# A change to a kernel

A Trainium2 kernel in raw Bass. Each change is traced through the code before it is run; then its result is given, and at the end why.

## The inputs

The reference program's inputs, by name, type and shape:

~~~text
L0_attn_a_x: float32 [2, 1024, 128]
L0_attn_a_Wq: float32 [128, 128]
L0_attn_a_Wk: float32 [128, 128]
L0_attn_a_Wv: float32 [128, 128]
L0_attn_a_Wo: float32 [128, 128]
L0_attn_b_fwd_a_logit: float32 [128]
L0_attn_b_fwd_Wx: float32 [128, 128]
L0_attn_b_fwd_bx: float32 [128]
L0_attn_b_fwd_Wgx: float32 [128, 128]
L0_attn_b_fwd_bgx: float32 [128]
L0_attn_b_fwd_Wga: float32 [128, 128]
L0_attn_b_fwd_bga: float32 [128]
L0_attn_b_fwd_Wo: float32 [128, 128]
L0_attn_b_fwd_bo: float32 [128]
L0_attn_b_bwd_a_logit: float32 [128]
L0_attn_b_bwd_Wx: float32 [128, 128]
L0_attn_b_bwd_bx: float32 [128]
L0_attn_b_bwd_Wgx: float32 [128, 128]
L0_attn_b_bwd_bgx: float32 [128]
L0_attn_b_bwd_Wga: float32 [128, 128]
L0_attn_b_bwd_bga: float32 [128]
L0_attn_b_bwd_Wo: float32 [128, 128]
L0_attn_b_bwd_bo: float32 [128]
L0_attn_b_ld_W: float32 [128, 128]
L0_attn_b_ld_b: float32 [128]
L0_ffn_weight: float32 [128, 128]
L0_ffn_alpha: float32 [1]
L0_ffn_bias: float32 [128]
L1_attn_a_Wq: float32 [128, 128]
L1_attn_a_Wk: float32 [128, 128]
L1_attn_a_Wv: float32 [128, 128]
L1_attn_a_Wo: float32 [128, 128]
L1_attn_a_bo: float32 [128]
L1_attn_b_W_query: float32 [16, 128, 8]
L1_attn_b_W_key: float32 [16, 128, 8]
L1_attn_b_W_val: float32 [16, 128, 8]
L1_attn_b_W_out: float32 [16, 8, 128]
L1_ffn_Wg: float32 [128, 8]
L1_ffn_We: float32 [128, 128]
L1_ffn_be: float32 [128]
~~~

## The kernel

This version passes the check below. Parts that the changes do not touch are left out, as marked.

~~~python
from contextlib import ExitStack
import numpy as np
import concourse.bass as bass
from concourse import mybir
ALU = mybir.AluOpType
ACT = mybir.ActivationFunctionType
AX = mybir.AxisListType
F32 = mybir.dt.float32
BF16 = mybir.dt.bfloat16
F16 = mybir.dt.float16
P = 128
B, S = 2, 1024
N = B * S
NC = N // 512
NT = N // P
H, D = 16, 8
NP = 9
R = NP * D
M0 = P - 3
SCALE = float(D) ** -0.5
LN_EPS = 1e-5
DEN_EPS = 1e-8
HALF = 16
QT = P - 1 - 2 * HALF
WT = -(-S // QT)
QW = WT * QT
KW = WT * P
PADW = HALF + QW + HALF + 3
# ... lines 29 to 31 left out
UNITS = B * H
KT = S // P
VC = 3 * (D + 1)
# ... lines 35 to 42 left out
WI = {n: i for i, n in enumerate(W_NAMES)}
BI = {n: i for i, n in enumerate(B_NAMES)}
def build(nc, xT, weights, biases, wg, out, stages=8):
    with ExitStack() as ctx:
        def sb(name, shape, dt=F32):
            return ctx.enter_context(nc.sbuf_tensor(name, shape, dt))
        def sem(name):
            return ctx.enter_context(nc.semaphore(name))
        q_dram = nc.dram_tensor("q_dram", (P, 3, B * QW), BF16).ap()
        k_dram = nc.dram_tensor("k_dram", (3, P, B * KW), BF16).ap()
        bank = [ctx.enter_context(nc.psum_tensor(f"bank{i}", [P, 512], F32)) for i in range(2)]
        wide = ctx.enter_context(nc.psum_tensor("wide", [P, 6, 512], F32))
        def bk(i):
            return wide[:, i, :] if i < 6 else bank[i - 6][:, :]
# ... lines 57 to 59 left out
        xp = sb("xp", [P, B, PADW])
# ... lines 61 to 73 left out
        hmask = sb("hmask", [P, H])
        hmaskT = sb("hmaskT", [H, H, D + 1])
# ... lines 76 to 81 left out
        xwin = big[:, 0:B * KW].rearrange("p (b t k) -> p b t k", b=B, t=WT)
        kf = big[:, B * KW:2 * B * KW]
        V = sb("V", [P, B * WT, H, D + 1])
        o = 2 * B * KW
        A = big[:, o:o + B * WT * P].rearrange("p (t f) -> p t f", f=P)
        o += B * WT * P
        pt = big[:, o:o + 4 * 1056].rearrange("p (n c) -> p n c", n=4)
        aT = sq
# ... lines 90 to 98 stand in the diff
        Kf, Qf = (a[:, 0:RING_F * S].rearrange("p (n c) -> p n c", n=RING_F) for a in (Ks, Qs))
        mx = sb("mx", [P, 2, KT, 2])
        nm = sb("nm", [P, RING_W, B * WT])
        mres = sb("mres", [B * WT, 2, P])
        mp = big[0:B * WT, o + 4 * 1056:o + 4 * 1056 + RING_W * 3 * P // 2].bitcast(BF16).rearrange(
            "p (u n c) -> p u n c", u=RING_W, n=3)
        num = sb("num", [P, 2, WT, D + 1])
        den = sb("den", [P, 2, WT])
        rden = sb("rden", [P, 2, WT])
        q0f = sb("q0f", [P, B])
        q0m = sb("q0m", [P, B, H])
        s0 = big[0:H, o:o + B * WT * P].rearrange("p (b t k) -> p b t k", b=B, t=WT)
        s0s = sb("s0s", [H, B, 4])
        s0t = sb("s0t", [P, B, WT, H])
        o0 = sb("o0", [H, B, H, D + 1])
        o0s = sb("o0s", [H, B, D + 1])
        z0 = sb("z0", [H, B, H, D])
        q0x = sb("q0x", [H, B, 3])
# ... lines 117 to 131 left out
        ln_const, win_const, moe_const = sem("ln_const"), sem("win_const"), sem("moe_const")
        q0_const = sem("q0_const")
        tw = sem("tw")
        tw_sum = sem("tw_sum")
        ea_ready = sem("ea_ready")
        x_new = sem("x_new")
        ln_mean, ln_cent, ln_sq, ln_var = sem("ln_mean"), sem("ln_cent"), sem("ln_sq"), sem("ln_var")
# ... lines 139 to 152 stand in the diff
        mrow_f = [sem(f"mrow_f{i}") for i in range(RING_F)]
        st_ready = sem("st_ready")
        exp_done = sem("exp_done")
        sm_ready, sm_read = sem("sm_ready"), sem("sm_read")
        nm_ready = sem("nm_ready")
        mt_ready = sem("mt_ready")
        split_act = sem("split_act")
# ... lines 160 to 170 left out
        def w(name):
            return W[:, WI[name], :]
        def bcol(name):
            return bias[:, BI[name]:BI[name] + 1]
        def xch(t, c):
            return t[:, 512 * c:512 * c + 512]
        def xn(c):
            b, o = c // 2, HALF + 512 * (c % 2)
            return xp[:, b, o:o + 512]
        def xnt(t):
            b, o = t // KT, HALF + P * (t % KT)
# ... lines 182 to 201 stand in the diff
        G_BASE = [0, H, H + UNITS]
        nst = min(stages, 8)
        LN_MEAN, LN_STD = (0, 1, 0, 1), (2, 0, 2, 1)
        R_U, R_G = [NC, 4 * NC], [2 * NC, 5 * NC]
        R_SQ = 7 * NC
        R_OUT = R_SQ + 4 * NC
        R_GELU2 = R_OUT + NC
# ... lines 209 to 211 left out
        block = ctx.enter_context(nc.Block())
        @block.sync
        def _(sp):
            for c in range(NC):
                sp.dma_start(xch(x, c), xT[:, 512 * c:512 * c + 512]).then_inc(x_loaded, 16)
                sp.wait_ge(x_loaded, 16 * (c + 1))
            sp.dma_start(W[:, :, :], weights).then_inc(w_loaded, 16)
# ... lines 219 to 233 stand in the diff
                sp.dma_start(q[0:R, :], rows.unsqueeze(0).broadcast_to((3, 3 * D, w))).then_inc(loaded, 16)
                w = k.shape[1]
                for j in range(3):
                    rows = k_dram[j, bass.ds(h * D, D), kcols:kcols + w]
                    sp.dma_start(k[j * 24:j * 24 + 24, :],
                                 rows.unsqueeze(1).broadcast_to((D, 3, w))).then_inc(loaded, 16)
            def place_maximum(g, q, n, qt, slot, rows):
                sp.wait_ge(split_dve, 2 * g + 4)
                for i in range(3):
                    sp.dma_start(q[M0 + i:M0 + i + 1, slot, 0:n * qt], mp[0:n, slot, i, 0:qt]).then_inc(rows, 16)
            def windowed_attention():
# ... lines 245 to 252 left out
                def head(i, j, last):
                    h = i * RING_W + j
                    if not last:
                        sp.wait_ge(st_ready, B * h + B)
# ... lines 257 to 259 left out
                with sp.Fori(0, H // RING_W - 1) as i:
                    for j in range(RING_W):
                        head(i, j, False)
                for j in range(RING_W):
                    head(H // RING_W - 1, j, True)
            def full_attention(layer):
                def load(h, b, slot):
                    load_operands(Qf[:, slot, :], Kf[:, slot, :], h, b * S, b * S, aug_f[slot])
                def place(u, slot):
                    place_maximum(G_BASE[layer] + u, Qf, KT, P, slot, mrow_f[slot])
# ... lines 270 to 272 left out
                def slot(i, j, last):
# ... lines 274 to 276 left out
                    if not last:
                        sp.wait_ge(st_ready, ST_BASE[layer] + (s + 1) * KT)
                        load(i * (RING_F // B) + (RING_F + j) // B, j % B, j)
                with sp.Fori(0, UNITS // RING_F - 1) as i:
# ... lines 281 to 284 left out
            for stage in range(nst):
                if stage in (0, 4, 6):
# ... lines 287 to 289 left out
                    if layer == 0:
                        sp.wait_ge(win_const, 1)
# ... lines 292 to 294 left out
            for c in range(NC):
                sp.wait_ge(x_new, NC * (nst - 1) + c + 1)
                sp.dma_start(out[:, 512 * c:512 * c + 512], xch(x, c)).then_inc(stored, 16)
            sp.wait_ge(stored, 16 * NC)
        @block.gpsimd
        def _(pool):
# ... lines 301 to 313 left out
            step(pool.memset(xp[:, :, 0:HALF], 0.0))
            step(pool.memset(xp[:, :, HALF + S:PADW], 0.0))
            pool.drain().then_inc(ln_const, 1)
            step(pool.memset(V[:, :, :, D:D + 1], 1.0))
            step(pool.memset(Vb[:, :, :, 0, D:D + 1], 1.0))
            step(pool.memset(Vb[:, :, :, 1:3, D:D + 1], 0.0))
            step(pool.memset(hmask[:, :], 1.0))
            select(hmask[:, :], ALU.is_ge, 0.0, 0, [[-D, H]], 1)
            select(hmask[:, :], ALU.is_ge, 0.0, D - 1, [[D, H]], -1)
            step(pool.memset(hmaskT[:, :, :], 1.0))
            select(hmaskT[:, :, :], ALU.is_equal, 0.0, 0, [[-1, H], [0, D + 1]], 1)
# ... lines 325 to 332 left out
            select(maskq[:, :, 0:P - 1], ALU.is_ge, NEG, 2 * HALF, [[0, WT], [-1, P - 1]], 1)
            select(maskq[:, :, 0:P - 1], ALU.is_gt, NEG, -HALF, [[QT, WT], [1, P - 1]], 0)
            select(maskq[:, :, 0:P - 1], ALU.is_gt, NEG, S + HALF, [[-QT, WT], [-1, P - 1]], 0)
            step(pool.memset(maskk[:, :, :], 0.0))
            select(maskk[:, :, :], ALU.is_ge, NEG, 0, [[0, WT], [-1, QT]], 1)
            select(maskk[:, :, :], ALU.is_ge, NEG, 2 * HALF, [[0, WT], [1, QT]], -1)
            select(maskk[:, :, :], ALU.is_gt, NEG, -HALF, [[QT, WT], [0, QT]], 1)
            select(maskk[:, :, :], ALU.is_gt, NEG, S + HALF, [[-QT, WT], [0, QT]], -1)
# ... lines 341 to 349 left out
            def remainder(slot, n):
                pool.tensor_tensor(lo[:, slot, 0:n], pt[:, slot, 0:n], pth[:, slot, 0:n],
                                   ALU.subtract).then_inc(lo_pool, 1)
            if nst > 0:
                with pool.Fori(0, UNITS // BODY_W) as i:
                    for j in range(BODY_W):
                        pool.wait_ge(exp_done, i * BODY_W + j + 2)
                        remainder(j % 4, QW)
            for layer in (1, 2):
                if nst > 2 * layer + 2:
                    with pool.Fori(0, UNITS) as i:
                        for j in range(KT):
                            pool.wait_ge(exp_done, ST_BASE[layer] + i * KT + j + 2)
                            remainder(j % 4, LO_F)
        @block.tensor
        def _(pe):
            def mm(o, l, r, start=True, stop=True, **kw):
                return nc.tensor.matmul(o, l, r, start=start, stop=stop, **kw)
            def layernorm(k):
                def mean(c):
# ... lines 370 to 375 left out
                    mm(bk(LN_MEAN[c]), meanw[:, :], xch(x, c)).then_inc(ln_mean, 1)
                def variance(c):
# ... lines 378 to 380 left out
                    for t in range(4 * c, 4 * c + 4):
                        ins = mm(bk(3)[:, t:t + 1], sq[:, P * t:P * t + P], meanw[:, 0:1])
                    ins.then_inc(ln_var, 1)
                def spread(c):
# ... lines 385 to 387 left out
                    mm(bk(LN_STD[c]), ones[:, :], res[:, c % 2, :]).then_inc(ln_b, 1)
                if k == 6:
                    pe.wait_ge(m_act, M_ACT)
                for step, c in ((mean, 0), (mean, 1), (variance, 0), (mean, 2), (variance, 1), (spread, 0),
                                (mean, 3), (variance, 2), (spread, 1), (variance, 3), (spread, 2), (spread, 3)):
                    step(c)
            def ternary():
                pe.wait_ge(tw, 1)
                mm(bk(6)[:, 0:1], ones[:, :], ts_[:, 0:1]).then_inc(tw_sum, 1)
            def project_qkv(layer):
# ... lines 398 to 421 stand in the diff
                        cols = kf[:, b * KW + t * P:b * KW + (t + k) * P].rearrange("p (t k) -> p t k", k=P)
                        ins = mm(bk(3 * b + t // 5)[0:H, 0:k * QT].rearrange("p (t k) -> p t k", k=QT),
                                 q0m[:, b, :], cols[:, :, HALF:HALF + QT])
                    ins.then_inc(g0, 1)
                pe.wait_ge(g0a, 2)
                for b in range(B):
                    for t in range(WT):
                        ins = nc.tensor.transpose(bk(6)[:, (b * WT + t) * H:(b * WT + t + 1) * H],
                                                  s0[:, b, t, :], ident[0:H, 0:H])
                ins.then_inc(g0, 1)
                pe.wait_ge(g0v, 4)
                for b in range(B):
                    for t in range(WT):
                        ins = mm(bk(7)[0:H, 160 * b:160 * b + H * (D + 1)], s0t[:, b, t, :],
                                 V[:, b * WT + t, :, :].rearrange("p h d -> p (h d)"),
# ... lines 437 to 439 left out
                for b in range(B):
                    ins = mm(bk(6)[:, 400 + b:401 + b], z0[:, b, :, :].rearrange("p h d -> p (h d)"),
                             ones[0:H, 0:1])
                ins.then_inc(g0, 1)
            def windowed_attention():
# ... lines 445 to 447 left out
                def maxima(u, j):
                    pe.wait_ge(sm_read, u + 1)
                    k0, q0 = j % B * KW, j % B * QW
                    for t in range(0, WT, 4):
                        k = min(4, WT - t)
                        mm(bk(t // 4)[0:QT, 0:k * P], identb[0:QT, 0:QT],
                           maskq[0:QT, t:t + k, :].rearrange("p t k -> p (t k)"))
                        for y in range(t, t + k):
                            ins = mm(bk(t // 4)[0:QT, (y - t) * P:(y - t + 1) * P],
                                     Qw[0:M0, j // B, q0 + y * QT:q0 + (y + 1) * QT],
# ... lines 458 to 460 left out
                def turn(h, slot):
                    pe.wait_ge(sm_read, B * h + B + 1)
                    pe.wait_ge(split_dve, 2 * h + 1)
                    nc.tensor.transpose(bk(7)[0:B * WT, 0:QT], nm[0:QT, slot, :],
                                        ident[0:QT, 0:QT]).then_inc(mt_ready, 1)
                def scores(u, j):
                    pe.wait_ge(exp_done, u + 1)
                    k0, q0 = j % B * KW, j % B * QW
                    for t in range(0, WT, 5):
                        k = min(5, WT - t)
                        mm(bk(3 + t // 5)[:, 0:k * QT], identb[:, :],
                           maskk[:, t:t + k, :].rearrange("p t k -> p (t k)"))
                        for y in range(t, t + k):
                            ins = mm(bk(3 + t // 5)[:, (y - t) * QT:(y - t + 1) * QT],
                                     Kw[:, j // B, k0 + y * P:k0 + (y + 1) * P],
                                     Qw[:, j // B, q0 + y * QT:q0 + (y + 1) * QT],
                                     start=False, stop=True, skip_group_check=True)
                    ins.then_inc(st_ready, 1)
                def values(u, j, h, b):
                    pe.wait_ge(lo_pool, u + 1)
                    pe.wait_ge(evac, 4 * u + 1)
                    for t in range(WT):
                        v = Vb[:, b * WT + t, bass.ds(h, 1), :, :].rearrange("p h n d -> p (h n d)")
                        o = bk(6)[0:QT, t * VC:(t + 1) * VC]
                        mm(o, pth[:, j % 4, t * QT:(t + 1) * QT], v, stop=False)
                        ins = mm(o, lo[:, j % 4, t * QT:(t + 1) * QT], v, start=False)
# ... lines 487 to 491 left out
                for h in range(2):
                    turn(h, h)
                pe.wait_ge(mrow_w[0], 48)
                scores(0, 0)
                def unit(i, j, last):
# ... lines 497 to 503 left out
                    if j % B == 1 and left > 3:
                        turn(i * RING_W + (j // B + 2), (j // B + 2) % RING_W)
# ... lines 506 to 509 left out
                        maxima(u + LEAD, n % BODY_W)
                    values(u, j, i * RING_W + j // B, j % B)
                with pe.Fori(0, UNITS // BODY_W - 1) as i:
                    for j in range(BODY_W):
                        unit(i, j, False)
                for j in range(BODY_W):
                    unit(UNITS // BODY_W - 1, j, True)
# ... lines 517 to 524 stand in the diff
                        mm(bk(4 + y), Qf[0:M0, j, t * P:(t + 1) * P],
                           Kf[0:M0, j, 512 * y:512 * y + 512]).then_inc(sm_ready, 1)
                def turn(u, j):
                    pe.wait_ge(nm_ready, u0 - UNITS + u + 1)
                    pe.wait_ge(split_dve, 2 * (G_BASE[layer] + u) + 1)
                    nc.tensor.transpose(bk(7)[0:KT, 0:P], nm[:, j, 0:KT], ident[:, :]).then_inc(mt_ready, 1)
                def scores(u, j, t):
                    pe.wait_ge(exp_done, st0 + u * KT + t)
                    for y in range(2):
                        ins = mm(bk(2 * (t % 2) + y), Kf[:, j, t * P:(t + 1) * P],
                                 Qf[:, j, 512 * y:512 * y + 512])
                    ins.then_inc(st_ready, 1)
                def values(u, j, t, h, b):
                    n = st0 + u * KT + t
# ... lines 539 to 542 left out
                    v = Vb[:, b * KT + t, bass.ds(h, 1), :, :].rearrange("p h n d -> p (h n d)")
                    for y in range(KT):
                        o = bk(6)[:, y * VC:(y + 1) * VC]
                        mm(o, pth[:, t % 4, y * P:(y + 1) * P], v, start=(t == 0 and y == 0), stop=False,
                           skip_group_check=True)
                        ins = mm(o, lo[:, t % 4, y * P:(y + 1) * P], v, start=False, stop=(t == KT - 1),
                                 skip_group_check=True)
                    ins.then_inc(pv_steps, 1)
                for u in range(2):
# ... lines 552 to 558 stand in the diff
                def slot(i, j, last):
                    s = i * RING_F + j
                    nxt = not last or j + 1 < RING_F
                    smx = not last or j + 2 < RING_F
                    for t in range(KT):
                        if t < KT - 2:
                            scores(s, j, t + 2)
                        elif nxt:
                            if t == KT - 2:
                                pe.wait_ge(mrow_f[(j + 1) % RING_F], 48 * (use0 + i + 1 + (j + 1) // RING_F))
                            scores(s + 1, (j + 1) % RING_F, t + 2 - KT)
# ... lines 570 to 574 left out
                        if t == 0 and nxt:
                            turn(s + 1, (j + 1) % RING_F)
# ... lines 577 to 581 left out
            def project_out(layer):
                n0 = AT_BASE[layer]
                pe.wait_ge(evac, 4 * UNITS * (layer + 1) + 4)
                chunks = ([(b * WT + t, k, QT) for b, t, k in QCH] if layer == 0
                          else [(4 * c, 4, P) for c in range(NC)])
                for n, (t, k, q) in enumerate(chunks):
# ... lines 588 to 592 left out
                pe.wait_ge(at_out, n0 + len(chunks))
                if layer == 0:
                    pe.wait_ge(g0v, 16)
                for c in range(NC):
                    mm(bk(4 + c), w("wo%d" % layer), xch(aT, c)).then_inc(o_mm, 1)
            def ffn(k):
                pe.wait_ge(tw, 5)
                for c in range(NC):
                    pe.wait_ge(xn_ready, NC * (1 + 2 * k) + c + 1)
                    mm(bk(4 + c), tern[:, :], xn(c)).then_inc(f_mm, 1)
            def recurrent():
                pe.wait_ge(xn_ready, NC * 3)
                n = 0
                for d in range(2):
                    p = "fb"[d]
                    for c in range(NC):
# ... lines 609 to 612 left out
                        mm(bk(c), w(p + "_x"), rg[:, 0, 512 * c:512 * c + 512]).then_inc(r_pe, 1)
                    for c in range(NC):
# ... lines 615 to 618 left out
                        mm(bk(4 + 2 * (n % 2)), w(p + "_gx"), u).then_inc(r_pe, 1)
                        mm(bk(5 + 2 * (n % 2)), w(p + "_ga"), u).then_inc(r_pe, 1)
                        n += 1
                pe.wait_ge(r_dve, R_SCAN)
                for c in range(NC):
                    mm(bk(c), w("f_o"), rg[:, 1, 512 * c:512 * c + 512], stop=False)
                    mm(bk(c), w("b_o"), rg[:, 2, 512 * c:512 * c + 512], start=False).then_inc(r_pe, 1)
                for c in range(NC):
                    pe.wait_ge(r_act, R_GELU2 + c + 1)
                    mm(bk(4 + c), w("ld"), rb[:, 0, 512 * c:512 * c + 512]).then_inc(r_pe, 1)
            def moe(k):
                pe.wait_ge(xn_ready, NC * (6 + 2 * k))
                for t in range(NT):
                    ins = mm(bk(0)[:, t * E:(t + 1) * E], xnt(t), wgs[:, :])
                ins.then_inc(m_pe, 1)
                for c in range(NC):
                    mm(bk(4 + c), w("we"), xn(c)).then_inc(m_pe, 1)
                pe.wait_ge(moe_const, 1)
                pe.wait_ge(m_dve, M_DVE * k + 10)
                mm(bk(1)[:, 0:P], tri[:, :], moh[:, :]).then_inc(m_pe, 1)
                mm(bk(2)[:, 0:P], ones[:, :], moh[:, :]).then_inc(m_pe, 1)
                for c in range(NC):
                    pe.wait_ge(m_dve, M_DVE * k + 17 + c + 1)
                    mm(bk(c), ones[:, :], res[:, c % 2, :]).then_inc(m_pe, 1)
# ... lines 643 to 663 left out
        def _(act):
            def fn(o, i, f, **kw):
                return nc.scalar.activation(o, i, f, **kw)
            def layernorm(k):
                def root(c):
                    act.wait_ge(ln_var, NC * k + c + 1)
                    fn(ln_s[:, 0, 4 * c:4 * c + 4], bk(3)[:, 4 * c:4 * c + 4], ACT.Sqrt,
                       bias=epsc[:, 0:1]).then_inc(ln_std, 1)
                for c in range(NC):
                    act.wait_ge(ln_cent, NC * k + c + 1)
                    fn(xch(sq, c), xch(xc, c), ACT.Square).then_inc(ln_sq, 1)
                    if c > 0:
                        root(c - 1)
                root(NC - 1)
            def project_qkv(layer):
                if layer == 0:
                    act.wait_ge(xn_ready, NC)
# ... lines 681 to 707 stand in the diff
                    for t in range(0, WT, 5):
                        k = min(5, WT - t)
                        n = min(k * QT, S - t * QT)
                        src = bk(3 * b + t // 5)[0:H, 0:n]
                        dst = s0[:, b, t:t + k, HALF:HALF + QT] if n == k * QT else s0[:, b, t, HALF:HALF + n]
                        if n == k * QT:
                            src = src.rearrange("p (t k) -> p t k", k=QT)
                        ins = fn(dst, src, ACT.Exp, bias=s0s[:, b, 1:2], scale=SCALE)
                    ins.then_inc(g0a, 1)
            def split_part(g, rows, cols, j, step):
                o = mp[0:rows, j, step, 0:cols]
                if step == 0:
                    act.wait_ge(mt_ready, g + 1)
                    fn(o, bk(7)[0:rows, 0:cols], ACT.Copy).then_inc(split_act, 1)
                else:
                    act.wait_ge(split_dve, 2 * g + 3)
                    fn(o, mres[0:rows, j % 2, 0:cols], ACT.Copy).then_inc(split_act, 1)
            def windowed_attention():
# ... lines 726 to 730 left out
                def unit(i, j, last):
# ... lines 732 to 734 left out
                    fn(pt[:, j % 4, 0:5 * 2 * QT].rearrange("p (g c) -> p g c", g=2), wide[:, 3:5, 0:5 * QT],
                       ACT.Exp, scale=SCALE)
                    fn(pt[:, j % 4, 10 * QT:11 * QT], wide[:, 5, 0:QT], ACT.Exp, scale=SCALE).then_inc(exp_done, 1)
# ... lines 738 to 745 left out
            def full_attention(layer):
                st0, g0 = ST_BASE[layer], G_BASE[layer]
                for step in range(2):
                    split_part(g0, KT, P, 0, step)
                def unit(i, j, last):
                    s = i * RING_F + j
                    for t in range(KT):
                        n = st0 + s * KT + t
                        act.wait_ge(st_ready, n + 1)
                        act.wait_ge(pv_steps, n + 1)
                        fn(pt[:, t % 4, 0:S].rearrange("p (g c) -> p g c", g=2),
                           wide[:, 2 * (t % 2):2 * (t % 2) + 2, :], ACT.Exp, scale=SCALE).then_inc(exp_done, 1)
                        if t in (1, 3) and (not last or j + 1 < RING_F):
                            split_part(g0 + s + 1, KT, P, (j + 1) % RING_F, t // 2)
# ... lines 760 to 764 left out
            def project_out(layer):
                n0 = AT_BASE[layer]
                if layer == 0:
                    for n, (b, t, k) in enumerate(QCH):
                        act.wait_ge(at_mm, n0 + n + 1)
                        c = min(k * QT, S - t * QT)
                        fn(aT[:, b * S + t * QT:b * S + t * QT + c], bk(n % 2)[:, 0:c], ACT.Copy).then_inc(at_out, 1)
                else:
                    for c in range(NC):
                        act.wait_ge(at_mm, n0 + c + 1)
                        fn(xch(aT, c), bk(c % 2), ACT.Copy).then_inc(at_out, 1)
            def recurrent():
                def r(ins):
                    ins.then_inc(r_act, 1)
                for c in range(NC):
                    act.wait_ge(xn_ready, NC * 2 + c + 1)
                    r(fn(rg[:, 0, 512 * c:512 * c + 512], xn(c), ACT.Gelu_apprx_tanh))
                fn(eas[:, 0:1], bcol("f_a"), ACT.Sigmoid).then_inc(ea_ready, 1)
                fn(eas[:, 1:2], bcol("b_a"), ACT.Sigmoid).then_inc(ea_ready, 1)
                for d in range(2):
                    p = "fb"[d]
                    for c in range(NC):
                        act.wait_ge(r_pe, 3 * NC * d + c + 1)
                        r(fn(rg[:, 1 + d, 512 * c:512 * c + 512], bk(c), ACT.Identity, bias=bcol(p + "_bx")))
                    for c in range(NC):
                        k = 2 * ((NC * d + c) % 2)
                        act.wait_ge(r_pe, 3 * NC * d + NC + 2 * c + 2)
                        r(fn(rb[:, 0, 512 * (NC * d + c):512 * (NC * d + c) + 512], bk(4 + k), ACT.Sigmoid, bias=bcol(p + "_bgx")))
                        r(fn(rb[:, 1, 512 * (NC * d + c):512 * (NC * d + c) + 512], bk(5 + k), ACT.Sigmoid, bias=bcol(p + "_bga")))
                for d in range(2):
                    for c in range(NC):
                        at = 512 * (NC * d + c)
                        act.wait_ge(r_dve, 2 * (NC * d + c) + 1)
                        r(fn(rc[:, at:at + 512], rb[:, 1, at:at + 512], ACT.Square))
                        act.wait_ge(r_act, R_SQ + 2 * (NC * d + c) + 1)
                        r(fn(rc[:, at:at + 512], rc[:, at:at + 512], ACT.Sqrt, scale=-1.0, bias=ones[:, 0:1]))
                for c in range(NC):
                    act.wait_ge(r_pe, 6 * NC + c + 1)
                    act.wait_ge(r_dve, R_HB)
                    r(fn(rg[:, 0, 512 * c:512 * c + 512], bk(c), ACT.Identity, scale=0.5, bias=eas[:, 3:4]))
                for c in range(NC):
                    act.wait_ge(r_dve, R_HB + c + 1)
                    r(fn(rb[:, 0, 512 * c:512 * c + 512], rg[:, 0, 512 * c:512 * c + 512], ACT.Gelu_apprx_tanh))
            def moe(k):
                act.wait_ge(m_dve, M_DVE * k + 2)
                fn(me[:, :, :], me[:, :, :], ACT.Exp).then_inc(m_act, 1)
                for c in range(NC):
                    act.wait_ge(m_pe, M_PE * k + 7 + c + 1)
                    fn(xch(mgb, c), bk(c), ACT.Copy).then_inc(m_act, 1)
# ... lines 814 to 830 left out
        def _(dve):
            def tt(o, a, b, op):
                return nc.vector.tensor_tensor(o, a, b, op)
            def spread(y, column):
                return tt(diag[:, y, :, :], ident[:, :].unsqueeze(1).broadcast_to((P, 4, P)),
                          column.unsqueeze(2).broadcast_to((P, 4, P)), ALU.mult)
            def layernorm(k):
                def centre(c):
                    dve.wait_ge(ln_mean, NC * k + c + 1)
                    tt(xch(xc, c), xch(x, c), bk(LN_MEAN[c]), ALU.subtract).then_inc(ln_cent, 1)
# ... lines 841 to 848 left out
                def normalise(c):
                    dve.wait_ge(ln_b, NC * k + c + 1)
                    tt(xn(c), xch(xc, c), bk(LN_STD[c]), ALU.mult).then_inc(xn_ready, 1)
# ... lines 852 to 854 left out
            def ternary():
# ... lines 856 to 865 left out
                                        ALU.mult).then_inc(tw, 1)
                dve.wait_ge(tw, 4)
                tt(tern[:, :], tg[:, 0, :], tg[:, 1, :], ALU.subtract).then_inc(tw, 1)
            def project_qkv(layer):
                if layer == 0:
                    for b in range(B):
                        dve.wait_ge(xn_ready, NC)
# ... lines 873 to 894 stand in the diff
                ins.then_inc(g0v, 1)
                for b in range(B):
                    dve.wait_ge(g0, b + 1)
                    for t in range(0, WT, 5):
                        c = min(5 * QT, S - t * QT)
                        ins = nc.vector.tensor_reduce(q0x[:, b, t // 5:t // 5 + 1],
                                                      bk(3 * b + t // 5)[0:H, 0:c], AX.X, ALU.max)
                    ins.then_inc(q0_max, 1)
                    dve.wait_ge(q0_max, 1 + 2 * b)
                    nc.vector.tensor_reduce(s0s[:, b, 0:1], q0x[:, b, :], AX.X, ALU.max).then_inc(q0_max, 1)
                    dve.wait_ge(q0_max, 2 + 2 * b)
                    nc.vector.tensor_scalar(s0s[:, b, 1:2], s0s[:, b, 0:1], -SCALE, None, ALU.mult).then_inc(g0v, 1)
                dve.wait_ge(g0, 3)
                nc.vector.tensor_copy(s0t[:, :, :, :].rearrange("p b t h -> p (b t h)"),
                                      bk(6)[:, 0:B * WT * H]).then_inc(g0v, 1)
                dve.wait_ge(g0, 4)
                k = 4
                for b in range(B):
                    tt(o0[:, b, :, :], bk(7)[0:H, 160 * b:160 * b + H * (D + 1)].rearrange("p (h d) -> p h d", h=H),
# ... lines 914 to 918 left out
                    nc.vector.reciprocal(s0s[:, b, 2:3], o0s[:, b, D:D + 1]).then_inc(g0v, 1)
                    dve.wait_ge(g0v, k + 3)
                    nc.vector.tensor_scalar(o0s[:, b, 0:D], o0s[:, b, 0:D], s0s[:, b, 2:3], None,
                                            ALU.mult).then_inc(g0v, 1)
                    dve.wait_ge(g0v, k + 4)
                    tt(z0[:, b, :, :], hmaskT[:, :, 0:D], o0s[:, b, 0:D].unsqueeze(1).broadcast_to((H, H, D)),
# ... lines 925 to 928 left out
            def split_maximum(g, rows, cols, j, step):
                src, o, r = bk(7)[0:rows, 0:cols], mp[0:rows, j, :, 0:cols], mres[0:rows, j % 2, 0:cols]
                if step == 0:
                    dve.wait_ge(split_act, 2 * g + 1)
                    tt(r, src, o[:, 0, :], ALU.subtract).then_inc(split_dve, 1)
                else:
                    dve.wait_ge(split_act, 2 * g + 2)
                    tt(o[:, 2, :], r, o[:, 1, :], ALU.subtract).then_inc(split_dve, 1)
            def remainder(slot, a, b):
                tt(lo[:, slot, a:b], pt[:, slot, a:b], pth[:, slot, a:b], ALU.subtract).then_inc(lo_dve, 1)
            def divide(g, q, tiles, t0, h, eps, y, step):
                n, d = num[0:q, y, 0:tiles, :], den[0:q, y, 0:tiles]
                src = bk(6)[0:q, 0:tiles * VC].rearrange("p (t n d) -> p t d n", t=tiles, d=D + 1)
                if step == 0:
                    nc.vector.tensor_reduce(n, src, AX.X, ALU.add).then_inc(evac, 1)
                elif step == 1:
                    dve.wait_ge(evac, 4 * g + 5)
                    nc.vector.tensor_scalar(d, n[:, :, D], eps, None, ALU.add).then_inc(evac, 1)
                elif step == 2:
                    dve.wait_ge(evac, 4 * g + 6)
                    nc.vector.reciprocal(rden[0:q, y, 0:tiles], d).then_inc(evac, 1)
                else:
                    dve.wait_ge(evac, 4 * g + 7)
                    tt(A[0:q, t0:t0 + tiles, bass.ds(h * D, D)], n[:, :, 0:D],
                       rden[0:q, y, 0:tiles].unsqueeze(2).broadcast_to((q, tiles, D)), ALU.mult).then_inc(evac, 1)
            def windowed_attention():
# ... lines 955 to 966 left out
                for h in range(2):
                    for step in range(2):
                        split_maximum(h, B * WT, QT, h, step)
                def unit(i, j, last):
# ... lines 971 to 979 left out
                    if j % B == 1 and left > 3:
                        split_maximum(i * RING_W + (j // B + 2), B * WT, QT, (j // B + 2) % RING_W, 0)
                    if j > 0:
                        quotients(1, 1)
                    if j % B == 1 and left > 3:
                        split_maximum(i * RING_W + (j // B + 2), B * WT, QT, (j // B + 2) % RING_W, 1)
# ... lines 986 to 998 left out
            def full_attention(layer):
# ... lines 1000 to 1002 left out
                def maximum(u, j, t, y):
                    dve.wait_ge(sm_ready, sm0 + (u * KT + t) * 2 + y + 1)
                    nc.vector.tensor_reduce(mx[:, j % 2, t, y:y + 1], bk(4 + y), AX.X, ALU.max).then_inc(sm_read, 1)
                def collect(u, j):
                    dve.wait_ge(sm_read, sm0 + (u + 1) * KT * 2 + 1)
                    nc.vector.tensor_reduce(nm[:, j, 0:KT], mx[:, j % 2, :, :], AX.X, ALU.max,
                                            negate=True).then_inc(nm_ready, 1)
                for u in range(2):
# ... lines 1011 to 1019 stand in the diff
                    smx = not last or j + 2 < RING_F
                    def quotients(d, step):
                        k = j - d
                        if step == 0:
                            dve.wait_ge(pv_steps, st0 + (s - d + 1) * KT + 4)
                        divide(u0 + s - d, P, KT, (k % B) * KT, i * (RING_F // B) + k // B, eps, k % 2, step)
# ... lines 1026 to 1028 left out
                    def split_next(step):
                        if nxt:
                            split_maximum(G_BASE[layer] + s + 1, KT, P, (j + 1) % RING_F, step)
                    def collect_next():
                        if nxt:
                            collect(s + 1, (j + 1) % RING_F)
# ... lines 1035 to 1037 left out
                    for t in range(KT):
                        dve.wait_ge(exp_done, st0 + s * KT + t + 2)
# ... lines 1040 to 1053 left out
            def add_projection(layer, stage):
# ... lines 1055 to 1058 left out
                for c in range(NC):
# ... lines 1060 to 1063 left out
                    else:
                        tt(xch(x, c), bk(4 + c), xch(x, c), ALU.add).then_inc(x_new, 1)
# ... lines 1066 to 1070 left out
            def recurrent():
# ... lines 1072 to 1076 left out
                for d in range(2):
                    for c in range(NC):
                        at = 512 * (NC * d + c)
                        dve.wait_ge(r_act, R_G[d] + 2 * c + 2)
                        a = rb[:, 1, at:at + 512]
                        r(nc.vector.tensor_scalar(a, a, eas[:, d:d + 1], None, ALU.mult))
                        g = rb[:, 0, at:at + 512]
                        r(tt(g, g, rg[:, 1 + d, 512 * c:512 * c + 512], ALU.mult))
                for d in range(2):
                    for c in range(NC):
                        at = 512 * (NC * d + c)
                        dve.wait_ge(r_act, R_SQ + 2 * (NC * d + c) + 2)
                        dve.wait_ge(r_dve, 2 * (NC * d + c) + 2)
                        g = rb[:, 0, at:at + 512]
                        r(tt(g, g, rc[:, at:at + 512], ALU.mult))
                for d in range(2):
                    for b in range(B):
                        at = N * d + S * b
                        dve.wait_ge(r_dve, 2 * 2 * NC + 2 * NC)
                        a, g, h = rb[:, 1, at:at + S], rb[:, 0, at:at + S], rg[:, 1 + d, S * b:S * b + S]
# ... lines 1097 to 1100 left out
                r(tt(eas[:, 2:3], bcol("f_bo"), bcol("b_bo"), ALU.add))
# ... lines 1102 to 1104 left out
                for c in range(NC):
                    dve.wait_ge(r_act, R_OUT + c + 1)
                    y = rg[:, 0, 512 * c:512 * c + 512]
                    r(tt(y, y, xn(c), ALU.add))
                for c in range(NC):
# ... lines 1110 to 1113 left out
                    tt(xch(x, c), y, xch(x, c), ALU.add).then_inc(x_new, 1)
            def moe(k):
# ... lines 1116 to 1126 left out
                m(tt(me[:, :, :], logits, wide8(mst[:, 0, :]), ALU.subtract))
# ... lines 1128 to 1130 left out
                m(tt(me[:, :, :], me[:, :, :], wide8(mst[:, 2, :]), ALU.mult))
                m(nc.vector.tensor_reduce(mst[:, 3, :], me[:, :, :], AX.X, ALU.max))
                m(tt(mw[:, :, :], me[:, :, :], wide8(mst[:, 3, :]), ALU.is_equal))
                m(tt(mw[:, :, :], mw[:, :, :], rank[:, :, :], ALU.mult))
                m(nc.vector.tensor_reduce(mst[:, 4, :], mw[:, :, :], AX.X, ALU.max))
                onehot = moh[:, :].rearrange("p (t e) -> p t e", e=E)
                m(tt(onehot, mw[:, :, :], wide8(mst[:, 4, :]), ALU.is_equal))
# ... lines 1138 to 1142 left out
                m(tt(mt2[:, :, :], mt2[:, :, :], mt1[:, :, :], ALU.subtract))
                m(tt(mloc[:, :, :], bk(1)[:, 0:P].rearrange("p (t e) -> p t e", e=E),
# ... lines 1145 to 1147 left out
                m(tt(mgate[:, :], mst[:, 5, :], mst[:, 3, :], ALU.mult))
# ... lines 1149 to 1153 left out
                for c in range(NC):
# ... lines 1155 to 1159 left out
                    tt(xch(x, c), y, xch(x, c), ALU.add).then_inc(x_new, 1)
# ... lines 1161 to 1181 left out
def kernel(**inputs):
# ... lines 1183 to 1187 left out
    rec = {f"{p}_{n}": a[f"L0_attn_b_{q}_W{m}"] for p, q in (("f", "fwd"), ("b", "bwd"))
# ... lines 1189 to 1194 left out
    bs = {f"{p}_{n}": a[f"L0_attn_b_{q}_{m}"] for p, q in (("f", "fwd"), ("b", "bwd"))
          for n, m in (("a", "a_logit"), ("bx", "bx"), ("bgx", "bgx"), ("bga", "bga"), ("bo", "bo"))}
    bs.update(ld_b=a["L0_attn_b_ld_b"], ffn_b=a["L0_ffn_bias"], bo=a["L1_attn_a_bo"], be=a["L1_ffn_be"],
              alpha=np.repeat(a["L0_ffn_alpha"], P))
# ... lines 1199 to 1205 left out
    aps = [nc.dram_tensor(n, v.shape, F32, kind="ExternalInput").ap() for n, v in arrays.items()]
    out = nc.dram_tensor("outT", (P, N), F32, kind="ExternalOutput").ap()
# ... lines 1208 to 1210 left out
~~~

## The check

Each version is built for the chip and then run in the instruction-level simulator with its race detector on. The run must end, and the outputs must be finite and agree with the reference within bounds. A version can fail by a data race, a semaphore race, a deadlock, NaN or inf, wrong values, a read of memory that it has not written, or a refusal by the build. The simulator fills memory that was never written with NaN and refuses most reads of bytes that still belong to an earlier tile.

## Change 1, to the kernel above

~~~diff
--- before.py
+++ after.py
@@ -90,9 +90,9 @@
         pth = big[:, o:o + 4 * 1056].bitcast(BF16).rearrange("p (n c two) -> p n c two", n=4, two=2)[:, :, :, 1]
         lo = kf.bitcast(F16)[:, 0:4 * 1056].rearrange("p (n c) -> p n c", n=4)
         Vb = sb("Vb", [P, B * WT, H, 3, D + 1], BF16)
-        res = sb("res", [P, 2, 512])
-        diag = res[:, :, :].rearrange("p n (t c) -> p n t c", c=P)
-        parts = sb("parts", [P, 2, 3, 512], BF16)
+        res = sb("res", [P, 3, 512])
+        diag = res[:, 0:2, :].rearrange("p n (t c) -> p n t c", c=P)
+        parts = sb("parts", [P, 3, 3, 512], BF16)
         Ks = sb("Ks", [P, RING_W * B * KW], BF16)
         Qs = sb("Qs", [P, RING_W * B * QW], BF16)
         Kw, Qw = (a[:, :].rearrange("p (n c) -> p n c", n=RING_W) for a in (Ks, Qs))
@@ -139,14 +139,13 @@
         ln_std, ln_rstd, ln_diag = sem("ln_std"), sem("ln_rstd"), sem("ln_diag")
         ln_b, xn_ready = sem("ln_b"), sem("xn_ready")
         win_ready = sem("win_ready")
-        qk_mm = sem("qk_mm")
-        part_act = sem("part_act")
-        part_dve = sem("part_dve")
-        qk_out = [sem(f"qk_out{i}") for i in range(2)]
-        v_mm, v_out = sem("v_mm"), sem("v_out")
-        v_dve = sem("v_dve")
+        proj_mm = sem("proj_mm")
+        part1, residue = sem("part1"), sem("residue")
+        part2, part3 = sem("part2"), sem("part3")
+        qk_out = [sem(f"qk_out{i}") for i in range(3)]
         lo_pool, lo_dve = sem("lo_pool"), sem("lo_dve")
-        q0_copied, kf_done, q0_max = sem("q0_copied"), sem("kf_done"), sem("q0_max")
+        full_copy = sem("full_copy")
+        q0_max = sem("q0_max")
         aug_w = [sem(f"aug_w{i}") for i in range(RING_W)]
         aug_f = [sem(f"aug_f{i}") for i in range(RING_F)]
         mrow_w = [sem(f"mrow_w{i}") for i in range(RING_W)]
@@ -182,20 +181,33 @@
             return xp[:, b, o:o + P]
         QCH = [(b, t, min(5, WT - t)) for b in range(B) for t in range(0, WT, 5)]
         KCH = [(b, t, min(4, WT - t)) for b in range(B) for t in range(0, WT, 4)]
-        def qk_chunks(layer):
+        VCH = [(b, t, min(4, WT - t)) for b in range(B) for t in range(0, WT, 4)]
+        def chunks(layer):
             if layer == 0:
                 for b, t, n in QCH:
-                    yield 0, xp[:, b, HALF + t * QT:HALF + (t + n) * QT], n * QT, b * QW + t * QT
+                    yield "q", xp[:, b, HALF + t * QT:HALF + (t + n) * QT], n * QT, b * QW + t * QT
                 for b, t, n in KCH:
-                    yield 1, xwin[:, b, t:t + n, :], n * P, b * KW + t * P
+                    yield "k", xwin[:, b, t:t + n, :], n * P, b * KW + t * P
+                for b, t, n in VCH:
+                    yield "v", None, n * P, b * WT + t
             else:
-                for i in range(2):
+                for i in "qk":
                     for c in range(NC):
                         yield i, xn(c), 512, 512 * c
+                for c in range(NC):
+                    yield "v", None, 512, 4 * c
+        CH_BASE = [0] + [len(QCH) + len(KCH) + len(VCH) + 3 * NC * i for i in range(3)]
         QK_BASE = [0] + [len(QCH) + len(KCH) + 2 * NC * i for i in range(3)]
-        VCH = [[(b * WT + t, min(4, WT - t)) for b in range(B) for t in range(0, WT, 4)],
-               [(4 * c, 4) for c in range(NC)], [(4 * c, 4) for c in range(NC)]]
-        V_BASE = [0, len(VCH[0]), len(VCH[0]) + NC, len(VCH[0]) + 2 * NC]
+        FULL_COPIES = B + len(KCH) + len(VCH)
+        CBUF = 3
+        def chunk_buffers(layer, n, kind, cols, at):
+            src, r = bk(n % CBUF)[:, 0:cols], res[:, n % CBUF, 0:cols]
+            if kind == "v":
+                def by_head(a):
+                    return a.rearrange("p (t h d) -> p t h d", h=H, d=D)
+                return by_head(src), by_head(r), [Vb[:, at:at + cols // P, :, i, 0:D] for i in range(3)]
+            m = n - CH_BASE[layer] + QK_BASE[layer]
+            return src, r, [parts[:, m % CBUF, i, 0:cols] for i in range(3)]
         AT_BASE = [0, len(QCH), len(QCH) + NC]
         ST_BASE = [0, UNITS, UNITS + UNITS * KT]
         SM_BASE = [0, UNITS, UNITS + UNITS * KT * 2]
@@ -219,15 +231,18 @@
             sp.dma_start(bias[:, :], biases).then_inc(w_loaded, 16)
             sp.dma_start(wgs[:, :], wg).then_inc(w_loaded, 16)
             def store_parts(layer):
-                for n, (i, _, cols, at) in enumerate(qk_chunks(layer), QK_BASE[layer]):
-                    sp.wait_ge(part_dve, 2 * n + 2)
-                    dst = (k_dram[:, :, at:at + cols].rearrange("a p c -> p a c") if i
-                           else q_dram[:, :, at:at + cols])
-                    sp.dma_start(dst, parts[:, n % 2, :, 0:cols]).then_inc(qk_out[n % 2], 16)
+                m = QK_BASE[layer]
+                for n, (kind, _, cols, at) in enumerate(chunks(layer), CH_BASE[layer]):
+                    if kind == "v":
+                        continue
+                    sp.wait_ge(part3, n + 1)
+                    dst = q_dram[:, :, at:at + cols] if kind == "q" else k_dram[:, :, at:at + cols].rearrange("a p c -> p a c")
+                    sp.dma_start(dst, parts[:, m % CBUF, :, 0:cols]).then_inc(qk_out[m % CBUF], 16)
+                    m += 1
             def parts_stored(layer):
                 n = QK_BASE[layer + 1]
-                sp.wait_ge(qk_out[0], 16 * ((n + 1) // 2))
-                sp.wait_ge(qk_out[1], 16 * (n // 2))
+                for i in range(CBUF):
+                    sp.wait_ge(qk_out[i], 16 * ((n + CBUF - 1 - i) // CBUF))
             def load_operands(q, k, h, qcols, kcols, loaded):
                 w = q.shape[1]
                 rows = q_dram[bass.ds(h * D, D), :, qcols:qcols + w].rearrange("d i t -> (d i) t")
@@ -398,24 +413,24 @@
                 pe.wait_ge(xn_ready, NC * ({0: 0, 1: 4, 2: 6}[layer] + 1))
                 if layer == 0:
                     pe.wait_ge(win_ready, 3)
-                wn = ("wq%d" % layer, "wk%d" % layer)
-                for n, (i, mov, cols, _) in enumerate(qk_chunks(layer), QK_BASE[layer]):
-                    if n >= 2:
-                        pe.wait_ge(part_dve, 2 * (n - 2) + 2)
-                    mm(bk(n % 2)[:, 0:cols], w(wn[i]), mov).then_inc(qk_mm, 1)
-                for g, (t0, k) in enumerate(VCH[layer], V_BASE[layer]):
-                    if g >= 2:
-                        pe.wait_ge(v_dve, 2 * g - 2)
-                    for y in range(k):
-                        t = t0 + y
-                        lhs = xwin[:, t // WT, t % WT, :] if layer == 0 else xnt(t)
-                        ins = mm(bk(2 + g % 2)[:, y * P:(y + 1) * P], lhs, w("wv%d" % layer))
-                    ins.then_inc(v_mm, 1)
+                for n, (kind, mov, cols, at) in enumerate(chunks(layer), CH_BASE[layer]):
+                    if n >= CBUF:
+                        pe.wait_ge(residue, n - CBUF + 1)
+                        if layer == 0:
+                            kinds = [c[0] + str(c[3] % QW) for c in list(chunks(0))[:n - CBUF + 1]]
+                            pe.wait_ge(full_copy, max(1, sum(k[0] != "q" or k == "q0" for k in kinds)))
+                    wn = w("w%s%d" % (kind, layer))
+                    if kind == "v":
+                        for t in range(at, at + cols // P):
+                            lhs = xwin[:, t // WT, t % WT, :] if layer == 0 else xnt(t)
+                            ins = mm(bk(n % CBUF)[:, (t - at) * P:(t - at + 1) * P], lhs, wn)
+                    else:
+                        ins = mm(bk(n % CBUF)[:, 0:cols], wn, mov)
+                    ins.then_inc(proj_mm, 1)
             def query_zero():
                 pe.wait_ge(q0_const, 1)
                 pe.wait_ge(g0v, 1)
-                pe.wait_ge(v_dve, 2 * V_BASE[1])
-                pe.wait_ge(part_dve, 2 * QK_BASE[1])
+                pe.wait_ge(part3, CH_BASE[1])
                 for b in range(B):
                     for t in range(0, WT, 5):
                         k = min(5, WT - t)
@@ -517,8 +532,7 @@
             def full_attention(layer):
                 u0, st0, sm0 = layer * UNITS, ST_BASE[layer], SM_BASE[layer]
                 use0 = (layer - 1) * (UNITS // RING_F)
-                pe.wait_ge(v_dve, 2 * V_BASE[layer + 1])
-                pe.wait_ge(part_dve, 2 * QK_BASE[layer + 1])
+                pe.wait_ge(part3, CH_BASE[layer + 1])
                 def maxima(u, j, t):
                     for y in range(2):
                         pe.wait_ge(sm_read, sm0 + (u * KT + t) * 2 + y)
@@ -552,7 +566,8 @@
                     pe.wait_ge(aug_f[u], 64 * (use0 + 1))
                     for t in range(KT):
                         maxima(u, u, t)
-                turn(0, 0)
+                        if u == 1 and t == KT // 2 - 1:
+                            turn(0, 0)
                 pe.wait_ge(mrow_f[0], 48 * (use0 + 1))
                 scores(0, 0, 0)
                 scores(0, 0, 1)
@@ -681,27 +696,28 @@
                     for b in range(B):
                         act.copy(xwin[:, b, :, P - 1:P],
                                  xp[:, b, HALF:HALF + 1].unsqueeze(1).broadcast_to((P, WT, 1))).then_inc(win_ready, 1)
-                for n, (i, _, cols, at) in enumerate(qk_chunks(layer), QK_BASE[layer]):
-                    act.wait_ge(qk_mm, n + 1)
-                    if n >= 2:
-                        act.wait_ge(qk_out[n % 2], 16 * (n // 2))
-                    o = parts[:, n % 2, :, 0:cols]
-                    if layer == 0 and i == 1:
-                        fn(kf[:, at:at + cols], bk(n % 2)[:, 0:cols], ACT.Copy).then_inc(kf_done, 1)
+                def second(n, r, o):
+                    act.wait_ge(residue, n + 1)
+                    fn(o, r, ACT.Copy).then_inc(part2, 1)
+                before = None
+                for n, (kind, _, cols, at) in enumerate(chunks(layer), CH_BASE[layer]):
+                    src, r, o = chunk_buffers(layer, n, kind, cols, at)
+                    act.wait_ge(proj_mm, n + 1)
+                    if kind != "v":
+                        m = n - CH_BASE[layer] + QK_BASE[layer]
+                        if m >= CBUF:
+                            act.wait_ge(qk_out[m % CBUF], 16 * (m // CBUF))
+                    fn(o[0], src, ACT.Copy).then_inc(part1, 1)
+                    if layer == 0 and kind == "k":
+                        fn(kf[:, at:at + cols], src, ACT.Copy).then_inc(full_copy, 1)
+                    elif layer == 0 and kind == "v":
+                        fn(V[:, at:at + cols // P, :, 0:D], src, ACT.Copy).then_inc(full_copy, 1)
                     elif layer == 0 and at % QW == 0:
-                        fn(q0f[:, at // QW:at // QW + 1], bk(n % 2)[:, 0:1], ACT.Copy).then_inc(q0_copied, 1)
-                    fn(o[:, 0, :], bk(n % 2)[:, 0:cols], ACT.Copy).then_inc(part_act, 1)
-                    act.wait_ge(part_dve, 2 * n + 1)
-                    fn(o[:, 1, :], res[:, n % 2, 0:cols], ACT.Copy).then_inc(part_act, 1)
-                for g, (t0, k) in enumerate(VCH[layer], V_BASE[layer]):
-                    act.wait_ge(v_mm, g + 1)
-                    src = bk(2 + g % 2)[:, 0:k * P].rearrange("p (t h d) -> p t h d", t=k, h=H)
-                    if layer == 0:
-                        fn(V[:, t0:t0 + k, :, 0:D], src, ACT.Copy)
-                    fn(Vb[:, t0:t0 + k, :, 0, 0:D], src, ACT.Copy).then_inc(v_out, 1)
-                    act.wait_ge(v_dve, 2 * g + 1)
-                    fn(Vb[:, t0:t0 + k, :, 1, 0:D],
-                       res[:, g % 2, 0:k * P].rearrange("p (t h d) -> p t h d", t=k, h=H), ACT.Copy).then_inc(v_out, 1)
+                        fn(q0f[:, at // QW:at // QW + 1], src[:, 0:1], ACT.Copy).then_inc(full_copy, 1)
+                    if before:
+                        second(*before)
+                    before = n, r, o[1]
+                second(*before)
             def query_zero():
                 act.wait_ge(g0v, 3)
                 for b in range(B):
@@ -873,22 +889,22 @@
                         for t in range(WT):
                             ins = nc.vector.tensor_copy(xwin[:, b, t, 0:P - 1], xp[:, b, QT * t:QT * t + P - 1])
                     ins.then_inc(win_ready, 1)
-                for n, (i, _, cols, _) in enumerate(qk_chunks(layer), QK_BASE[layer]):
-                    src, o, r = bk(n % 2)[:, 0:cols], parts[:, n % 2, :, 0:cols], res[:, n % 2, 0:cols]
-                    dve.wait_ge(part_act, 2 * n + 1)
-                    tt(r, src, o[:, 0, :], ALU.subtract).then_inc(part_dve, 1)
-                    dve.wait_ge(part_act, 2 * n + 2)
-                    tt(o[:, 2, :], r, o[:, 1, :], ALU.subtract).then_inc(part_dve, 1)
-                for g, (t0, k) in enumerate(VCH[layer], V_BASE[layer]):
-                    v = [Vb[:, t0:t0 + k, :, i, 0:D] for i in range(3)]
-                    src = bk(2 + g % 2)[:, 0:k * P].rearrange("p (t h d) -> p t h d", t=k, h=H)
-                    r = res[:, g % 2, 0:k * P].rearrange("p (t h d) -> p t h d", t=k, h=H)
-                    dve.wait_ge(v_out, 2 * g + 1)
-                    tt(r, src, v[0], ALU.subtract).then_inc(v_dve, 1)
-                    dve.wait_ge(v_out, 2 * g + 2)
-                    tt(v[2], r, v[1], ALU.subtract).then_inc(v_dve, 1)
+                def third(n, r, o):
+                    dve.wait_ge(part2, n + 1)
+                    tt(o[2], r, o[1], ALU.subtract).then_inc(part3, 1)
+                before = None
+                for n, (kind, _, cols, at) in enumerate(chunks(layer), CH_BASE[layer]):
+                    src, r, o = chunk_buffers(layer, n, kind, cols, at)
+                    dve.wait_ge(part1, n + 1)
+                    if n >= CBUF:
+                        dve.wait_ge(part3, n - CBUF + 1)
+                    tt(r, src, o[0], ALU.subtract).then_inc(residue, 1)
+                    if before:
+                        third(*before)
+                    before = n, r, o
+                third(*before)
             def query_zero():
-                dve.wait_ge(q0_copied, B)
+                dve.wait_ge(full_copy, FULL_COPIES)
                 dve.wait_ge(q0_const, 1)
                 for b in range(B):
                     ins = nc.vector.tensor_scalar(q0m[:, b, :], hmask[:, :], q0f[:, b:b + 1], None, ALU.mult)
@@ -1011,9 +1027,10 @@
                     for t in range(KT):
                         for y in range(2):
                             maximum(u, u, t, y)
-                collect(0, 0)
-                for step in range(2):
-                    split_maximum(G_BASE[layer], KT, P, 0, step)
+                        if u == 1 and t >= KT // 2 and t < KT // 2 + 2:
+                            split_maximum(G_BASE[layer], KT, P, 0, t - KT // 2)
+                    if u == 0:
+                        collect(0, 0)
                 def slot(i, j, last):
                     s = i * RING_F + j
                     nxt = not last or j + 1 < RING_F
~~~

### Trace

1. Hunks in order.
- SBUF: `res` grows to 3 slots, `diag` keeps slots 0:2, and `parts` grows to 3 slots.
- Semaphores: `proj_mm`, `part1`, `residue`, `part2`, `part3`, `qk_out[3]` and `full_copy` replace the qk/v sets.
- `chunks`, `CH_BASE`, `FULL_COPIES`, `chunk_buffers`: one stream of q, k and v chunks over banks 0..2.
- SP: stores wait on `part3`, with the slot from `m`.
- PE: projection ring of 3 banks; `query_zero` and `full_attention` wait on `part3`; `turn(0, 0)` moves into the maxima of u=1.
- ACT: part 1, an optional full copy, then the previous chunk's second part.
- DVE: residue, then the previous chunk's third part; `collect` and `split_maximum` move earlier.

2. Constants. QT=95, WT=11, QW=1045, KW=1408. QCH, KCH and VCH hold 6 chunks each. `CH_BASE`=[0,18,30,42] and `QK_BASE`=[0,12,20,28]. The widest chunk is 512 columns, which is one 2 KiB bank. Growth is 2048 bytes for `res` and 3072 for `parts`. The total cannot be formed because the sizes of `big` and others are left out. The semaphore count falls by one.

3. Is a bank overwritten before its readers finish? PE at n=3 waits `residue` ≥ 1 and `full_copy` ≥ 1. Chunk 0 is "q0", so its extra copy is counted. At n=9, the kinds of chunks 0..6 give q0, q0 and one k, so `full_copy` ≥ 3, which covers chunk 6. At n=17, chunks 0..14 give 2+6+3=11, covering chunk 14. ACT issues exactly these copies: q at `at % QW == 0` (n=0 and 3), every k and every v, 14 in all. `FULL_COPIES`=2+6+6=14. The residue for a chunk follows its `part1`, so both of the other reads are covered. Bank reuse is safe.

4. Layer starts. Layernorm's last users of banks 0..2 are the `normalise` reads, and PE waits for `xn_ready` of all four chunks. Layer 1 starts at n=18, bank 0, with `residue` ≥ 16 already met. `res` was read by PE before `ln_b`. DVE's first new write is behind `ln_b`, `xn_ready`, `proj_mm` and `part1`, so it is ordered.

5. The `res` ring. At n=3 DVE waits `part3` ≥ 1. Third(0) waited for `part2` ≥ 1, so ACT has finished reading slot 0. Third(n-1) reads what DVE wrote itself. The Trainium skill's VectorE page says the DRAIN does not make such a read safe. Here `part2` ≥ n comes from an ACT instruction that waited `residue` ≥ n, so a semaphore chain covers it.

6. The `parts` ring and DMA. ACT at m=3 waits `qk_out[0]` ≥ 16, at m=11 `qk_out[2]` ≥ 48, and at layer 1's m=12 `qk_out[0]` ≥ 64. Layer 0 used slot 0 for m=0,3,6,9, which is 64. Store m+3 cannot start before ACT has seen store m complete, so no two stores in flight share a semaphore. `parts_stored`: n=12 gives 4,4,4; n=20 gives 7,7,6; n=28 gives 10,9,9. These equal the uses. SP's counter `m` advances only for q and k, which precede v, so it matches `n - CH_BASE + QK_BASE`.

7. Can the interleave deadlock? ACT at iteration n needs `proj_mm` n+1. That needs residue n-3 and, at q or k, store m-3. The store needs third(n-3), issued by DVE in iteration n-2. It needs second(n-3), issued by ACT in iteration n-2. All of these precede. The closing `second(*before)` and `third(*before)` drain each layer, and part3 reaches 18.

8. V chunks. `by_head` gives [P,k,16,8] for source and residue, and `Vb[:, at:at+k, :, i, 0:D]` has the same shape. Layer 0's `at` is b*11+t and layer 1's is 4c. Column D, memset by Pool, is not touched. PE takes the t and `(t-at)*P` columns. Weight names come out as `wq0`, `wk0` and `wv0`. The local `chunks` in `project_out` shadows only within that function.

9. `query_zero` reads `kf`, `q0m` and `V`. DVE waits `full_copy` ≥ 14 before `q0m`, and PE waits `g0v` ≥ 1 and `part3` ≥ 18. So `kf` and `V` are complete before PE reads them, and ACT's reads of banks 0..2 are over before PE rewrites them. The removed `kf_done` has no printed wait.

10. Does the extra ACT copy meet DVE in one bank? Formerly `kf`, `V` and `q0f` were copied before the increment that released DVE. Now `fn(o[0], src...).then_inc(part1, 1)` comes first, and then `fn(kf..., src...)`. DVE can be reading the same bank in `tt(r, src, o[0], ...)`, and nothing orders the two. Both are reads, so no bytes can differ by order. The Trainium skill's PSUM page does say that ScalarE and VectorE reads of one bank × quadrant at once raise a collision on the chip, reads against reads included. This is a real hazard on silicon. An ordinary race detector needs one write among the two accesses. The printed check does not say that it counts two reads, so this remains the chief doubt.

11. The moved collect. With `sm0`=32, `collect(0,0)` waits `sm_read` ≥ 32+16+1=49. The windowed waits `u + 1` and `B * h + B + 1` show that the count runs one ahead, so 49 stands after the 16 maxima of u=0. It is met at the new place, and u=1 writes the other `mx` slot.

12. The moved turn and split. PE: maxima(1,1,0..3), then turn(0,0), then t=4..7. The turn waits `nm_ready` ≥ 1, which collect has already given, and `split_dve` ≥ 33. DVE handles t=0..4 and then split step 0, waiting on `split_act` ≥ 33. ACT's part needs `mt_ready` ≥ 17, from the turn. PE's maxima at t=4 come after the turn without needing the split, so DVE gets its data. Step 1, after t=5, waits `split_act` ≥ 34, and ACT got its `split_dve` ≥ 35 from step 0. While DVE is blocked, PE stops at most two banks ahead. There is no cycle. Bank 7 is separate from 4 and 5, and ACT and DVE read it one after the other. SP's `place` needs `split_dve` ≥ 36, which comes earlier than before. The loads for slot 1 had to precede it already, since the old split came only after both maxima.

13. Weighing. Ring indices, counts, same-engine reads and the moved prologue all close. The riskiest new access is ACT's full copy of a bank after `part1`. Its overwrite is closed by `pe.wait_ge(full_copy, ...)`, while its overlap with DVE's read is closed by nothing. If the check counts two reads of a bank as a conflict, the failure is B. Space, with 5 KiB added, is a smaller doubt. The forecast is a narrow pass.

Verdict before the run: it passes the check (chance of passing: 60 in 100).

### Result

The version failed with a data race.

~~~text
PsumBankConflict: PSUM bank conflict (core 0): DVE READ(wide) and the earlier Activation READ(wide) both use PSUM bank 2, partitions 0-31, and nothing orders them: the earlier instruction is Activation instruction #12 and engine DVE is only synchronized with Activation instructions through #11.
Prior Instruction I-7930 : ACT Activation out=[dt.float32@q0f_set:[[2, 128], [1, 1]]] in=[dt.float32@wide_set:[[3072, 128], [1, 1]], 0, 1, 0] func=ActivationFunctionType.Copy  update:S[full_copy]++1
Current Instruction I-9292 : DVE TensorTensor wait:S[part1]>=1 out=[dt.float32@res_set:[[1536, 128], [1, 475]]] in=[dt.float32@wide_set:[[3072, 128], [1, 475]], dt.bfloat16@parts_set:[[4608, 128], [1, 475]]] op=AluOpType.subtract  update:S[residue]++1
~~~

## Trying a fix

Step 10 found this. ACT #12 is the `q0f` copy, which `part1` ≥ 1 (through #11) does not cover; bank 2 is `bk(0)`. Every full copy must precede the `part1` increment, so that one moved line mends the `kf`, `V` and `q0f` copies.

~~~diff
--- before.py
+++ after.py
@@ -708,5 +708,4 @@
                         if m >= CBUF:
                             act.wait_ge(qk_out[m % CBUF], 16 * (m // CBUF))
-                    fn(o[0], src, ACT.Copy).then_inc(part1, 1)
                     if layer == 0 and kind == "k":
                         fn(kf[:, at:at + cols], src, ACT.Copy).then_inc(full_copy, 1)
@@ -715,4 +714,5 @@
                     elif layer == 0 and at % QW == 0:
                         fn(q0f[:, at // QW:at // QW + 1], src[:, 0:1], ACT.Copy).then_inc(full_copy, 1)
+                    fn(o[0], src, ACT.Copy).then_inc(part1, 1)
                     if before:
                         second(*before)
~~~

`part1` ≥ n + 1 now follows every ACT read of chunk n's bank, so the DVE subtraction comes after all of them. The order returns to that of the passing kernel. Counts of `part1` and `full_copy` stay the same, no wait moves, and no space is added. The remaining risk is a second fault that the early stop hid, chiefly in the later layers or in the moved `turn`, `collect` and `split_maximum`, whose counts close in the trace. Chance of passing: 86 in 100.

The patched version passed the check.

The pass confirms that moving the `part1` copy last orders ACT's reads before DVE's subtraction, so the patch cures the fault; the patched version was not run on a chip. It gives up the overlap of the full copies with that subtraction, which the chip forbids on one bank × quadrant. In layer 0 the PE waits on `full_copy` are now redundant, since `residue` implies them, but they do no harm. The check reports no other fault.

## Why change 1 failed

The deciding rule comes from the check's message and the Trainium skill's PSUM page: two engines may not access one bank × quadrant unordered, reads against reads included. Before the change, the `kf` and `q0f` copies stood before `part_act`, and the `V` copy before `v_out`. If the reads overlap on a chip, that page gives `PSUM_COLLISION`, status 1004, and mostly wrong data for the colliding readers.

The trace in hindsight. Step 10 found the pair and correctly stated that "nothing orders the two", then discounted it: "An ordinary race detector needs one write among the two accesses." That was assumed. Its sentence "Both are reads, so no bytes can differ by order" is false on a chip, where colliding readers mostly get wrong data. Step 13 therefore weighed a traced hazard as a mere doubt about the checker and forecast a narrow pass.

Step 3's closing "Bank reuse is safe" holds only for PE's overwrite; its `full_copy` wait says nothing to DVE. The recounted numbers hold: 14 full copies, 11 at n=17, `qk_out` waits of 16, 48 and 64, and `split_dve` 33, 35 and 36. The patched version's pass is consistent with steps 11 and 12 on the moved `collect`, `turn` and `split_maximum`, which it keeps.

To carry over. When a change moves one engine's PSUM access behind the increment that releases another engine, check that every access of the two to one bank × quadrant is still ordered. Two reads count as a conflict, and a wait that guards only the later overwrite does not order them.
